# A change to a kernel

A Trainium2 kernel in raw Bass for eight cores. Each change is traced through the code before it is run; then its result is given, and at the end why.

## The inputs

The reference program's inputs, by name, type and shape, before any split over the cores:

~~~text
L0_attn_x: float32 [2, 8192, 1024]
L0_attn_Wq: float32 [1024, 1024]
L0_attn_bq: float32 [1024]
L0_attn_Wk: float32 [1024, 1024]
L0_attn_bk: float32 [1024]
L0_attn_We: float32 [16, 200, 20]
L0_attn_Wr: float32 [16, 200, 20]
L0_attn_Wc: float32 [40, 64]
L0_attn_bc: float32 [64]
L0_attn_Wo: float32 [1024, 1024]
L0_attn_bo: float32 [1024]
L0_ffn_w_gate: float32 [2816, 1024]
L0_ffn_w_up: float32 [2816, 1024]
L0_ffn_w_down: float32 [1024, 2816]
L1_attn_Wi: float32 [1024, 1024]
L1_attn_Wf: float32 [1024, 1024]
L1_attn_Wg: float32 [1024, 1024]
L1_attn_conv_i: float32 [1024, 4]
L1_attn_conv_f: float32 [1024, 4]
L1_attn_g_norm_weight: float32 [1024]
L1_attn_Wo: float32 [1024, 1024]
L1_ffn_We: float32 [8, 1024, 1024]
L1_ffn_be: float32 [8, 1024]
L1_ffn_Wg: float32 [1024, 8]
L1_ffn_bg: float32 [8]
~~~

## The kernel

This version passes the check below. Parts that the changes do not touch are left out, as marked.

~~~python
import numpy as np
import concourse.bass as bass
import concourse.mybir as mybir
from concourse.alu_op_type import AluOpType
from concourse.bass_utils import run_bass_kernel_spmd
F32 = mybir.dt.float32
BF16 = mybir.dt.bfloat16
AF = mybir.ActivationFunctionType
AX = mybir.AxisListType
ALU = AluOpType
D = 1024
KC = D // 128
H = 16
DKH = 64
LOWR = 20
LEN = 200
LEN2 = LEN - 128
IFF = 2816
ICH = IFF // 128
NEXP = 8
WARM = 128
def _split(total, step):
    out, o = [], 0
    while o < total:
        n = min(step, total - o)
        out.append((o, n))
        o += n
    return out
class P:
    pass
def build_program(T_MAIN):
    TP = WARM + T_MAIN
    NT = TP // 128
    NTM = T_MAIN // 128
    GRA = _split(TP, 512)
    GRM = _split(T_MAIN, 512)
    NSL = _split(IFF, 512)
    nc = bass.Bass("TRN2", target_bir_lowering=False)
    pin = {}
    def din(name, shape):
        pin[name] = nc.dram_tensor(name, list(shape), F32, kind="ExternalInput").ap()
# ... lines 42 to 52 left out
    yout = nc.dram_tensor("y", [T_MAIN, D], F32, kind="ExternalOutput").ap()
    s_scr = nc.dram_tensor("s_scr", [TP, D], F32, kind="Internal").ap()
    x1_scr = nc.dram_tensor("x1_scr", [TP, D], F32, kind="Internal").ap()
    s1_scr = nc.dram_tensor("s1_scr", [T_MAIN, D], F32, kind="Internal").ap()
    wgu_scr = nc.dram_tensor("wgu_scr", [2 * ICH * 128, KC * 128], BF16, kind="Internal").ap()
    wd_scr = nc.dram_tensor("wd_scr", [KC * 128, ICH * 128], BF16, kind="Internal").ap()
    groups = {}
    def alloc(group, name, shape, dtype=F32):
        g = nc.sbuf_tensor(name, list(shape), dtype)
        groups.setdefault(group, []).append(g)
        return g.__enter__()
    def free_group(group):
        for g in reversed(groups.pop(group)):
            g.__exit__(None, None, None)
    sems = {}
    def sm(name):
        if name not in sems:
            sems[name] = nc.semaphore(name).__enter__()
        return sems[name]
    def wt(e, name, v):
        if v > 0:
            e.wait_ge(sm(name), v)
    pp = [nc.psum_tensor("pp%d" % i, [128, 512], F32).__enter__() for i in range(8)]
# ... lines 76 to 85 left out
    bn6 = alloc("all", "ln_bn6", (128, 12))
    mv = alloc("all", "ln_mv", (128, 2))
    var = alloc("all", "ln_var", (128, 1))
    qb = P()
    qb.amax = alloc("B", "q_amax", (128, 64))
    qb.scale = alloc("B", "q_scale", (128, 64))
    qb.v = alloc("B", "q_v", (128, D))
    qb.f1 = alloc("B", "q_f1", (128, D))
    qb.g = alloc("B", "q_g", (128, D))
    qb.sg = alloc("B", "q_sg", (128, D), BF16)
    wst = [alloc("A", "wst%d" % i, (128, D)) for i in range(2)]
    sst = alloc("A", "sst", (128, D))
    wq_sb = alloc("A", "wq_sb", (128, KC * D), BF16)
    wk_sb = alloc("A", "wk_sb", (128, KC * D), BF16)
    wo_sb = alloc("A", "wo_sb", (128, KC * D), BF16)
    ablk = alloc("A", "ablk", (128, KC * 128), BF16)
# ... lines 102 to 105 left out
    wrl_sb = alloc("W1", "wrl_sb", (128, 2 * LOWR), BF16)
    wc_sb = alloc("W1", "wc_sb", (LOWR, 2 * DKH), BF16)
    wet_sb = alloc("W1", "wet_sb", (LOWR, 2 * DKH), BF16)
    free_group("W1")
    QA = 2048
    qa = P()
    qa.amax = alloc("Aq", "qa_amax", (128, QA // 16))
    qa.scale = alloc("Aq", "qa_scale", (128, QA // 16))
    qa.v2 = [alloc("Aq", "qa_v%d" % i, (128, QA)) for i in range(2)]
    qa.f1 = alloc("Aq", "qa_f1", (128, QA))
    qa.g = alloc("Aq", "qa_g", (128, QA))
    qa.sg2 = [alloc("Aq", "qa_sg%d" % i, (128, QA), BF16) for i in range(2)]
    wstA = [alloc("Aq", "wstA%d" % i, (128, QA)) for i in range(2)]
    wqqA = alloc("Aq", "wqqA", (128, QA), BF16)
    recst = [alloc("Aq", "recst%d" % i, (128, 1408), BF16) for i in range(2)]
    GA = 512
    xnT = alloc("A2", "xnT", (128, KC * GA), BF16)
    qnT = alloc("A2", "qnT", (128, KC * GA), BF16)
    knT = alloc("A2", "knT", (128, KC * GA), BF16)
    mT = alloc("A2", "mT", (128, KC * GA), BF16)
    qss = alloc("A2", "qss", (128, H))
# ... lines 127 to 130 left out
    qf = alloc("A2", "qf", (128, D))
# ... lines 132 to 137 left out
    xqbf = alloc("B2", "xqbf", (128, D), BF16)
    tmpf = alloc("B2", "tmpf", (128, D))
# ... lines 140 to 142 left out
    h_sl = alloc("B2", "h_sl", (128, 1024))
# ... lines 144 to 186 left out
    for src, base in (("wg_nat", 0), ("wu_nat", ICH)):
# ... lines 188 to 192 left out
    NJ = len(wjobs)
    def job_width(j):
        return 1408 if wjobs[j][0] == "wd_nat" else 2 * D
    def job_loads(j):
        return sum(1 if wjobs[i][0] == "wd_nat" else 2 for i in range(j % 2, j + 1, 2))
    def job_tx(j):
        return job_loads(j)
    def steps_at(t):
        return [s for s in (2 * t, 2 * t + 1) if s < NJ]
    steps_end = [s for s in range(2 * NT, NJ + 1)]
    def group_of(t):
        return t // 4
    def sst_loads(u):
        return 16 * (u + 1 if u < 4 else 4 + 2 * (u - 3))
    BIAS = [("bq", bq_sb, D), ("bk", bk_sb, D), ("bo", bo_sb, D), ("bgE", bg_sb, NEXP)]
    def seg(j2, c, base, w):
        return j2[:, :].rearrange("p (j c) -> p j c", c=c)[:, :, base:base + w]
    def blocks(ap, c=128):
        return ap.rearrange("p (j c) -> p j c", c=c)
    XB = [xbuf2[:, 0:D], xbuf2[:, D:2 * D], xb4ext[:, 0:D], xb4ext[:, D:2 * D]]
    XD = [xbuf2[:, 0:D], xbuf2[:, D:2 * D], xde[:, 0:D], xde[:, D:2 * D]]
    def meet(e, k, last=None):
        if last is None:
            e.drain().then_inc(sm("meet"), 1)
        e.wait_ge(sm("meet"), 5 * k)
    def sp_program(e):
# ... lines 219 to 221 left out
        for u, (nm, dst, w) in enumerate(BIAS):
            wt(e, "sst_cast", u)
            e.dma_start(out=sst[0:1, 0:w], in_=pin[nm][:]).then_inc(sm("sst_ld"), 16)
        e.dma_start(out=xg_sb[0:128, 0:D], in_=pin["xg"][0:128, :]).then_inc(sm("xg_ld"), 16)
        e.dma_start(out=xg_sb[0:LEN2, D:2 * D], in_=pin["xg"][128:LEN, :]).then_inc(sm("xg_ld"), 16)
# ... lines 227 to 230 left out
        for i in range(2 * H):
            src = pin["WeL"] if i % 2 == 0 else pin["WrL"]
            wt(e, "sst_cast", 5 + i)
            e.dma_start(out=sst[0:128, 0:LOWR], in_=src[i // 2, 0:128, :]).then_inc(sm("sst_ld"), 16)
            e.dma_start(out=sst[0:LEN2, LOWR:2 * LOWR],
                        in_=src[i // 2, 128:LEN, :]).then_inc(sm("sst_ld"), 16)
        e.wait_ge(sm("mwarm_ld"), 16)
        e.wait_ge(sm("bc_ld"), 16)
        meet(e, 1)
        def job_out(j, i, n):
            rp = j % 2
            F = D if n == 2 else 1408
            before = job_tx(j) - n + i
            e.wait_ge(sm("wqq_full"), j + 1)
            wt(e, "rec_st%d" % rp, 16 * before)
            e.dma_start_transpose(blocks(recst[rp][:, 0:F]),
                                  blocks(wqqA[:, F * i:F * (i + 1)])).then_inc(sm("rec_tx%d" % rp), 16)
        def job_outs(j):
            n = 1 if wjobs[j][0] == "wd_nat" else 2
            for i in range(n):
                job_out(j, i, n)
        for t in range(NT):
            ti, g = t % 4, group_of(t)
# ... lines 254 to 259 left out
            wt(e, "k_mm", 2 * (t - 3))
            e.dma_start_transpose(seg(xnT, GA, 128 * ti, 128), blocks(xnbf[:, :])).then_inc(sm("xnT_tx"), 16)
            e.wait_ge(sm("qn_full"), t + 1)
            wt(e, "m_mm", KC * g)
            e.dma_start_transpose(seg(qnT, GA, 128 * ti, 128), blocks(qn_bf[:, :])).then_inc(sm("qnT_tx"), 16)
            e.wait_ge(sm("kn_full"), t + 1)
            e.dma_start_transpose(seg(knT, GA, 128 * ti, 128), blocks(kn_bf[:, :])).then_inc(sm("knT_tx"), 16)
            if ti == 3 or t == NT - 1:
                for t2 in range(4 * g, t + 1):
                    e.wait_ge(sm("s_full"), t2 + 1)
                    e.dma_start(out=s_scr[128 * t2:128 * (t2 + 1), :], in_=qf[:]).then_inc(sm("s_st"), 16)
        for s in steps_end:
            job_outs(s - 1)
        e.wait_ge(sm("s_st"), 16 * NT)
        e.wait_ge(sm("rec_st0"), 16 * job_tx(NJ - 2))
        e.wait_ge(sm("rec_st1"), 16 * job_tx(NJ - 1))
        meet(e, 2)
        for dst, base, nm in ((wgT, 0, "wgT_ld"), (wuT, ICH, "wuT_ld")):
            for sl in range(ICH):
                e.dma_start(out=seg(dst, IFF, 128 * sl, 128),
                            in_=blocks(wgu_scr[128 * (base + sl):128 * (base + sl + 1), :])).then_inc(sm(nm), 16)
        for sl in range(KC):
            e.dma_start(out=seg(wdT, D, 128 * sl, 128),
                        in_=blocks(wd_scr[128 * sl:128 * (sl + 1), :])).then_inc(sm("wdT_ld"), 16)
        def hq_out(t):
            par = t % 2
            for sb in range(3):
                u = 3 * t + sb
                nblk = 8 if sb < 2 else 6
                e.wait_ge(sm("hq_full"), u + 1)
                if sb == 0:
                    wt(e, "d_mm", t - 1)
                e.dma_start_transpose(hqT[:, :].rearrange("p (j c) -> p j c", c=256)[
                    :, 8 * sb:8 * sb + nblk, 128 * par:128 * (par + 1)],
                    blocks(xqbf[:, 0:128 * nblk])).then_inc(sm("hqT_tx%d" % par), 16)
# ... lines 295 to 345 left out
    def act_program(e):
        for c in range(3 * KC):
            src = pin[("Wq", "Wk", "Wo0")[c // KC]]
            wt(e, "wst_cast", c - 1)
            e.dma_start(out=wst[c % 2][:], in_=src[128 * (c % KC):128 * (c % KC + 1), :]).then_inc(
                sm("wst_ld%d" % (c % 2)), 16)
        for i, p in ((0, 128), (1, LEN2)):
            e.wait_ge(sm("lng_var"), i + 1)
            e.activation(out=var[0:p, :], in_=var[0:p, :], func=AF.Sqrt).then_inc(sm("lng_sd"), 1)
        for i in range(2 * H):
            h, half = i // 2, i % 2
# ... lines 357 to 359 left out
            e.activation(out=wet_sb[:, DKH * half:DKH * (half + 1)], in_=pp[0][0:LOWR, 0:DKH],
                         func=AF.Copy).then_inc(sm("wet_full"), 1)
            blk = ablk if half == 0 else bblk
            j = h // 2
            e.wait_ge(sm("ab_mm"), i + 1)
            e.wait_ge(sm("fill"), 4)
            e.activation(out=blk[64 * par:64 * (par + 1), 128 * j + 64 * par:128 * j + 64 * (par + 1)],
                         in_=pp[1][64 * par:64 * (par + 1), 0:DKH], func=AF.Copy).then_inc(sm("ab_full"), 1)
        meet(e, 1)
        def job_in(j):
            par, F = j % 2, job_width(j)
            wt(e, "wsgn", j - 1)
            if wjobs[j][0] == "wd_nat":
                _, sl, half = wjobs[j]
                e.dma_start(out=wstA[par][:, 0:F],
                            in_=pin["wd_nat"][128 * sl:128 * (sl + 1), 1408 * half:1408 * (half + 1)]).then_inc(
                    sm("wstA_ld%d" % par), 16)
            else:
                src, _, sls = wjobs[j]
                for i, sl in enumerate(sls):
                    e.dma_start(out=wstA[par][:, D * i:D * (i + 1)],
                                in_=pin[src][128 * sl:128 * (sl + 1), :]).then_inc(sm("wstA_ld%d" % par), 16)
            e.wait_ge(sm("wstA_ld%d" % par), 16 * job_loads(j))
            wt(e, "wqq_full", j - 1)
            e.activation(out=qa.v2[par][:, 0:F], in_=wstA[par][:, 0:F], func=AF.Abs).then_inc(sm("wabs"), 1)
            e.activation(out=qa.sg2[par][:, 0:F], in_=wstA[par][:, 0:F], func=AF.Sign).then_inc(sm("wsgn"), 1)
        def job_store(j):
            rp = j % 2
            if wjobs[j][0] == "wd_nat":
                _, sl, half = wjobs[j]
                e.wait_ge(sm("rec_tx%d" % rp), 16 * job_tx(j))
                e.dma_start(out=wd_scr[128 * sl:128 * (sl + 1), 1408 * half:1408 * (half + 1)],
                            in_=recst[rp][:, 0:1408]).then_inc(sm("rec_st%d" % rp), 16)
            else:
                _, base, sls = wjobs[j]
                for i, sl in enumerate(sls):
                    e.wait_ge(sm("rec_tx%d" % rp), 16 * (job_tx(j) - 1 + i))
                    e.dma_start(out=wgu_scr[128 * (base + sl):128 * (base + sl + 1), :],
                                in_=recst[rp][:, 0:D]).then_inc(sm("rec_st%d" % rp), 16)
        for t in range(NT):
            ti, g = t % 4, group_of(t)
            for s in steps_at(t):
                job_in(s)
                if s > 0:
                    job_store(s - 1)
            e.wait_ge(sm("ln0_var"), t + 1)
            e.activation(out=var[:, :], in_=var[:, :], func=AF.Sqrt).then_inc(sm("ln0_sd"), 1)
            for n in range(2):
                e.wait_ge(sm("q_mm"), 2 * t + n + 1)
                if t > 0:
                    e.wait_ge(sm("kn_full"), t)
                if ti == 0 and t > 0:
                    e.wait_ge(sm("s_st"), 16 * t)
                e.activation(out=qf[:, 512 * n:512 * (n + 1)], in_=pp[n][:], func=AF.Copy).then_inc(sm("qf_full"), 1)
            e.wait_ge(sm("q_ss"), t + 1)
            e.activation(out=qrv[:], in_=qss[:], func=AF.Sqrt).then_inc(sm("q_sd"), 1)
            for n in range(2):
                e.wait_ge(sm("k_mm"), 2 * t + n + 1)
                e.wait_ge(sm("qn_full"), t + 1)
                e.activation(out=qf[:, 512 * n:512 * (n + 1)], in_=pp[2 + n][:], func=AF.Copy).then_inc(sm("kf_full"), 1)
            e.wait_ge(sm("k_ss"), t + 1)
            e.activation(out=qrv[:], in_=qss[:], func=AF.Sqrt).then_inc(sm("k_sd"), 1)
            if ti == 3 or t == NT - 1:
                for t2 in range(4 * g, t + 1):
                    for n in range(2):
# ... lines 425 to 429 left out
                        ins = e.activation(out=qf[:, 512 * n:512 * (n + 1)], in_=pp[5 + n][:], func=AF.Copy)
                        if n == 1:
                            ins.then_inc(sm("s_full"), 1)
                        else:
                            ins.then_inc(sm("s_half"), 1)
        for s in steps_end:
            if s < NJ:
                job_in(s)
            job_store(s - 1)
        meet(e, 2)
        def gu_out(t):
            for sb in range(3):
                sls = NSL[2 * sb:2 * sb + 2]
                u = 3 * t + sb
                for si, (so, sn) in enumerate(sls):
                    e.wait_ge(sm("gu_mm"), u + 1)
                    if u > 0:
                        e.wait_ge(sm("hv"), u)
                        e.wait_ge(sm("hs"), u)
                    e.activation(out=h_sl[:, 512 * si:512 * si + sn], in_=pp[si][:, 0:sn],
                                 func=AF.Silu).then_inc(sm("h_silu"), 1)
                w = sum(sn for _, sn in sls)
                e.wait_ge(sm("h_full"), 2 * (u + 1))
                wt(e, "q_done", 1 + t + 1 + u if t < NT - 1 else NT + u)
                e.activation(out=qb.v[:, 0:w], in_=h_sl[:, 0:w], func=AF.Abs).then_inc(sm("hv"), 1)
                e.activation(out=qb.sg[:, 0:w], in_=h_sl[:, 0:w], func=AF.Sign).then_inc(sm("hs"), 1)
        def d_out(t):
            for n in range(2):
                e.wait_ge(sm("d_mm"), t + 1)
                if t > 0:
                    e.wait_ge(sm("x1_mul"), t)
                e.activation(out=g_t[:, 512 * n:512 * (n + 1)], in_=pp[6 + n][:], func=AF.Silu).then_inc(sm("g_full"), 1)
        for t in range(NT):
            e.wait_ge(sm("xn32_full"), t + 1)
            if t > 0:
                e.wait_ge(sm("q_done"), t + 3 * max(t - 1, 0))
            e.activation(out=qb.v[:, :], in_=tmpf[:], func=AF.Abs).then_inc(sm("xv"), 1)
            e.activation(out=qb.sg[:, :], in_=tmpf[:], func=AF.Sign).then_inc(sm("xs"), 1)
            if t >= 1:
                gu_out(t - 1)
            if t >= 2:
                d_out(t - 2)
        gu_out(NT - 1)
        d_out(NT - 2)
# ... lines 474 to 485 left out
        for t in range(NT):
            e.wait_ge(sm("ln1_var"), t + 1)
            e.activation(out=var[:, :], in_=var[:, :], func=AF.Sqrt).then_inc(sm("ln1_sd"), 1)
        for tm in range(NTM):
            zs = z_sb[:, NEXP * tm:NEXP * (tm + 1)]
            e.wait_ge(sm("z_mm"), tm + 1)
            e.activation(out=zs, in_=pp[3][:, 0:NEXP], func=AF.Copy).then_inc(sm("z_full"), 1)
            e.wait_ge(sm("znm"), tm + 1)
            e.wait_ge(sm("alp_ge"), tm + 1)
            e.activation(out=zscr[:], in_=zs, func=AF.Exp, bias=znm[:, 0:1], scale=1.0).then_inc(sm("z_exp"), 1)
            e.wait_ge(sm("zdf"), tm + 1)
            e.activation(out=zm2[:], in_=zm2[:], func=AF.Exp).then_inc(sm("z_exp2"), 1)
        def wim_ld(m, wi):
            c = 3 * m + wi
            src = pin[("Wi", "Wf", "Wgr")[wi]][:, 128 * m:128 * (m + 1)].rearrange("(a p) c -> p a c", p=128)
            if c < 2:
                e.wait_ge(sm("wg1_cast"), KC - 1 + c)
            else:
                e.wait_ge(sm("wim_cast"), c - 1)
            e.dma_start(out=blocks(wstC[c % 2][:, :]), in_=src).then_inc(sm("wstC_ld%d" % (c % 2)), 16)
        for m in range(KC):
            for wi in range(3):
# ... lines 508 to 543 left out
    def dve_program(e):
# ... lines 545 to 549 left out
        for u, (nm, dst, w) in enumerate(BIAS):
# ... lines 551 to 556 left out
        e.wait_ge(sm("sst_ld"), sst_loads(4))
        e.tensor_copy(out=wc_sb[:], in_=sst[0:LOWR, 0:2 * DKH]).then_inc(sm("sst_cast"), 1)
        stat = [0]
        def ln_stats(x, p, slot, nm, i):
            a, b = ln_ab[0:p, 2 * slot:2 * slot + 1], ln_ab[0:p, 2 * slot + 1:2 * slot + 2]
            e.bn_stats(out=bn6[0:p, 0:6], in_=x[:, 0:512]).then_inc(sm("ln_bn"), 1)
            e.bn_stats(out=bn6[0:p, 6:12], in_=x[:, 512:D]).then_inc(sm("ln_bn"), 1)
            stat[0] += 1
            e.wait_ge(sm("ln_bn"), 2 * stat[0])
            e.bn_aggr(out=mv[0:p, :], in_=bn6[0:p, 0:12]).then_inc(sm("ln_mv"), 1)
            e.wait_ge(sm("ln_mv"), stat[0])
            e.tensor_scalar(out=var[0:p, :], in0=mv[0:p, 1:2], scalar1=1e-5, scalar2=None,
                            op0=ALU.add).then_inc(sm(nm + "_var"), 1)
            e.wait_ge(sm(nm + "_sd"), i + 1)
            e.reciprocal(out=a, in_=var[0:p, :]).then_inc(sm("ln_a"), 1)
            e.wait_ge(sm("ln_a"), stat[0])
            e.scalar_tensor_tensor(out=b, in0=mv[0:p, 0:1], scalar=-1.0, in1=a,
                                   op0=ALU.mult, op1=ALU.mult).then_inc(sm("ln_b"), 1)
            e.wait_ge(sm("ln_b"), stat[0])
            return a, b
        for i, p in ((0, 128), (1, LEN2)):
# ... lines 578 to 580 left out
            e.tensor_scalar(out=xng_sb[0:p, D * i:D * (i + 1)], in0=x, scalar1=a, scalar2=b,
                            op0=ALU.mult, op1=ALU.add).then_inc(sm("xng_full"), 1)
        for i in range(2 * H):
            dst = wel_sb if i % 2 == 0 else wrl_sb
            e.wait_ge(sm("sst_ld"), sst_loads(5 + i))
            wt(e, "we_mm", i - 1)
            e.tensor_copy(out=dst[:], in_=sst[0:128, 0:2 * LOWR]).then_inc(sm("sst_cast"), 1)
        meet(e, 1)
        step = [0]
        def inc(ins):
            ins.then_inc(sm("q_step"), 1)
            step[0] += 1
        def quant(q, v, sg, out, F, done):
            nb = F // 16
            v3 = blocks(v, 16)
            inc(e.tensor_reduce(out=q.amax[:, 0:nb], in_=v3, axis=AX.X, op=ALU.max))
            e.wait_ge(sm("q_step"), step[0])
            inc(e.tensor_scalar(out=q.scale[:, 0:nb], in0=q.amax[:, 0:nb], scalar1=1.0 / 6.0, scalar2=1e-12,
                                op0=ALU.mult, op1=ALU.max))
            e.wait_ge(sm("q_step"), step[0])
            inc(e.reciprocal(out=q.amax[:, 0:nb], in_=q.scale[:, 0:nb]))
            e.wait_ge(sm("q_step"), step[0])
            inc(e.tensor_tensor(out=v3, in0=v3, in1=q.amax[:, 0:nb].unsqueeze(2).broadcast_to([128, nb, 16]),
                                op=ALU.mult))
            e.wait_ge(sm("q_step"), step[0])
            inc(e.tensor_scalar(out=q.g[:, 0:F], in0=v, scalar1=5.0, scalar2=2.0, op0=ALU.is_gt, op1=ALU.mult))
            for thr in (2.5, 3.5):
                e.wait_ge(sm("q_step"), step[0])
                inc(e.scalar_tensor_tensor(out=q.g[:, 0:F], in0=v, scalar=thr, in1=q.g[:, 0:F],
                                           op0=ALU.is_gt, op1=ALU.add))
            inc(e.tensor_scalar(out=q.f1[:, 0:F], in0=v, scalar1=0.25, scalar2=None, op0=ALU.is_gt))
            for thr in (0.75, 1.25, 1.75):
                e.wait_ge(sm("q_step"), step[0])
                inc(e.scalar_tensor_tensor(out=q.f1[:, 0:F], in0=v, scalar=thr, in1=q.f1[:, 0:F],
                                           op0=ALU.is_gt, op1=ALU.add))
            e.wait_ge(sm("q_step"), step[0])
            inc(e.scalar_tensor_tensor(out=q.g[:, 0:F], in0=q.f1[:, 0:F], scalar=0.5, in1=q.g[:, 0:F],
                                       op0=ALU.mult, op1=ALU.add))
            e.wait_ge(sm("q_step"), step[0])
            inc(e.tensor_tensor(out=q.g[:, 0:F], in0=q.g[:, 0:F], in1=sg, op=ALU.mult))
            e.wait_ge(sm("q_step"), step[0])
            e.tensor_tensor(out=blocks(out, 16), in0=blocks(q.g[:, 0:F], 16),
                            in1=q.scale[:, 0:nb].unsqueeze(2).broadcast_to([128, nb, 16]),
                            op=ALU.mult).then_inc(sm(done), 1)
        def job_quant(j):
            par, F = j % 2, job_width(j)
            e.wait_ge(sm("wabs"), j + 1)
            e.wait_ge(sm("wsgn"), j + 1)
            for rp in range(2):
                if j - 1 - rp >= 0:
                    jj = j - 1 - rp
                    e.wait_ge(sm("rec_tx%d" % (jj % 2)), 16 * job_tx(jj))
            quant(qa, qa.v2[par][:, 0:F], qa.sg2[par][:, 0:F], wqqA[:, 0:F], F, "wqq_full")
        def l2norm(t, dst, nm, full):
            inc(e.tensor_tensor(out=qb.v[:], in0=qf[:], in1=qf[:], op=ALU.mult))
            e.wait_ge(sm("q_step"), step[0])
            if nm == "k":
                e.wait_ge(sm("q_sd"), t + 1)
            e.tensor_reduce(out=qss[:], in_=blocks(qb.v[:, :], DKH), axis=AX.X, op=ALU.add).then_inc(sm(nm + "_ss"), 1)
            e.wait_ge(sm(nm + "_sd"), t + 1)
            inc(e.tensor_scalar(out=qrv[:], in0=qrv[:], scalar1=1e-12, scalar2=None, op0=ALU.max))
            e.wait_ge(sm("q_step"), step[0])
            inc(e.reciprocal(out=qrv[:], in_=qrv[:]))
            e.wait_ge(sm("q_step"), step[0])
            wt(e, nm + "nT_tx", 16 * t)
            e.tensor_tensor(out=blocks(dst[:, :], DKH), in0=blocks(qf[:, :], DKH),
                            in1=qrv[:, :].unsqueeze(2).broadcast_to([128, H, DKH]),
                            op=ALU.mult).then_inc(sm(full), 1)
        for t in range(NT):
            ti, g = t % 4, group_of(t)
            for s in steps_at(t):
                if s > 0:
                    job_quant(s - 1)
            e.wait_ge(sm("x_ld%d" % (t % 2)), 16 * (t // 2 + 1))
            a, b = ln_stats(XB[t % 2], 128, t, "ln0", t)
            wt(e, "xnT_tx", 16 * t)
            e.tensor_scalar(out=xnbf[:], in0=XB[t % 2], scalar1=a, scalar2=b,
                            op0=ALU.mult, op1=ALU.add).then_inc(sm("xnbf_full"), 1)
            e.wait_ge(sm("qf_full"), 2 * (t + 1))
            l2norm(t, qn_bf, "q", "qn_full")
            e.wait_ge(sm("kf_full"), 2 * (t + 1))
            l2norm(t, kn_bf, "k", "kn_full")
            if ti == 3 or t == NT - 1:
                gn = 128 * (ti + 1)
                for jj in range(KC):
                    e.wait_ge(sm("m_mm"), KC * g + jj + 1)
                    if g > 0:
                        e.wait_ge(sm("s_mm"), 8 * g)
                    e.tensor_scalar(out=mT[:, GA * jj:GA * jj + gn], in0=pp[4][:, 0:gn], scalar1=bc_sb[:, 0:1],
                                    scalar2=None, op0=ALU.add).then_inc(sm("mT_full"), 1)
        for s in steps_end:
            job_quant(s - 1)
        meet(e, 2)
        def gu_quant(t):
            for sb in range(3):
                sls = NSL[2 * sb:2 * sb + 2]
                u = 3 * t + sb
                w = sum(sn for _, sn in sls)
                for si, (so, sn) in enumerate(sls):
                    e.wait_ge(sm("h_silu"), 2 * u + si + 1)
                    e.tensor_tensor(out=h_sl[:, 512 * si:512 * si + sn], in0=h_sl[:, 512 * si:512 * si + sn],
                                    in1=pp[2 + si][:, 0:sn], op=ALU.mult).then_inc(sm("h_full"), 1)
                e.wait_ge(sm("hv"), u + 1)
                e.wait_ge(sm("hs"), u + 1)
                nx = min(t + 2, NT)
                for par in range(2):
                    e.wait_ge(sm("xqT_tx%d" % par), 16 * ((nx + 1 - par) // 2))
                if sb > 0:
                    e.wait_ge(sm("hqT_tx%d" % (t % 2)), 16 * (3 * (t // 2) + sb))
                elif t > 0:
                    e.wait_ge(sm("hqT_tx%d" % ((t - 1) % 2)), 16 * 3 * ((t - 1) // 2 + 1))
                quant(qb, qb.v[:, 0:w], qb.sg[:, 0:w], xqbf[:, 0:w], w, "hq_full")
                e.wait_ge(sm("hq_full"), u + 1)
                e.sem_inc(sm("q_done"), 1)
        for t in range(NT):
            e.wait_ge(sm("xb_ld%d" % (t % 4)), 16 * (t // 4 + 1))
            if t > 0:
                e.wait_ge(sm("xs"), t)
            e.tensor_scalar(out=tmpf[:], in0=XB[t % 4], scalar1=ln_ab[:, 2 * t:2 * t + 1],
                            scalar2=ln_ab[:, 2 * t + 1:2 * t + 2], op0=ALU.mult, op1=ALU.add).then_inc(sm("xn32_full"), 1)
            e.wait_ge(sm("xv"), t + 1)
            e.wait_ge(sm("xs"), t + 1)
            if t >= 2:
                e.wait_ge(sm("hqT_tx%d" % (t % 2)), 16 * 3 * ((t - 2) // 2 + 1))
            elif t == 1:
                e.wait_ge(sm("xqT_tx0"), 16)
            quant(qb, qb.v[:, :], qb.sg[:, :], xqbf[:, :], D, "xq_full")
            e.wait_ge(sm("xq_full"), t + 1)
            e.sem_inc(sm("q_done"), 1)
            if t >= 1:
                gu_quant(t - 1)
        gu_quant(NT - 1)
        meet(e, 3)
        for c in range(KC):
            e.wait_ge(sm("wstC_ld%d" % (c % 2)), 16 * (c // 2 + 1))
# ... lines 716 to 719 left out
        for t in range(NT):
# ... lines 721 to 723 left out
            e.tensor_scalar(out=xnbf_c[:], in0=XB[t % 2], scalar1=a, scalar2=b,
                            op0=ALU.mult, op1=ALU.add).then_inc(sm("xnc_full"), 1)
        for tm in range(NTM):
            zs = z_sb[:, NEXP * tm:NEXP * (tm + 1)]
# ... lines 728 to 731 left out
            inc(e.tensor_reduce(out=zm1[:], in_=zs, axis=AX.X, op=ALU.max))
            e.wait_ge(sm("q_step"), step[0])
            inc(e.tensor_scalar(out=zscr[:], in0=zs, scalar1=zm1[:, 0:1], scalar2=-1e30,
                                op0=ALU.is_ge, op1=ALU.mult))
            e.wait_ge(sm("q_step"), step[0])
            inc(e.tensor_tensor(out=zscr[:], in0=zscr[:], in1=zs, op=ALU.add))
            e.wait_ge(sm("q_step"), step[0])
            inc(e.tensor_reduce(out=zm2[:], in_=zscr[:], axis=AX.X, op=ALU.max))
            e.wait_ge(sm("q_step"), step[0])
            e.tensor_scalar(out=als, in0=zs, scalar1=zm2[:, 0:1], scalar2=None, op0=ALU.is_ge).then_inc(sm("alp_ge"), 1)
            e.tensor_scalar(out=znm[:], in0=zm1[:], scalar1=-1.0, scalar2=None, op0=ALU.mult).then_inc(sm("znm"), 1)
            e.tensor_tensor(out=zm2[:], in0=zm2[:], in1=zm1[:], op=ALU.subtract).then_inc(sm("zdf"), 1)
            e.wait_ge(sm("z_exp2"), tm + 1)
            inc(e.tensor_scalar(out=zm2[:], in0=zm2[:], scalar1=1.0, scalar2=None, op0=ALU.add))
            e.wait_ge(sm("q_step"), step[0])
            inc(e.reciprocal(out=zm2[:], in_=zm2[:]))
            e.wait_ge(sm("z_exp"), tm + 1)
            e.wait_ge(sm("alp_ge"), tm + 1)
            inc(e.tensor_tensor(out=als, in0=als, in1=zscr[:], op=ALU.mult))
            e.wait_ge(sm("q_step"), step[0])
            e.tensor_scalar_mul(out=als, in0=als, scalar1=zm2[:, 0:1]).then_inc(sm("alpha"), 1)
        e.memset(sqacc[:], 0.0).then_inc(sm("sq_zero"), 1)
# ... lines 754 to 895 left out
        def proj(out, bias, lhs, w, n, done):
            e.matmul(out[:], ones1[:], bias[0:1, 512 * n:512 * (n + 1)], start=True, stop=False)
            for k in range(KC):
                ins = e.matmul(out[:], lhs(k), w[:, D * k + 512 * n:D * k + 512 * (n + 1)],
                               start=False, stop=(k == KC - 1))
            ins.then_inc(sm(done), 1)
# ... lines 902 to 904 left out
            def xl(k):
                return xnT[:, GA * k + 128 * ti:GA * k + 128 * (ti + 1)]
# ... lines 907 to 925 left out
                    def ml(k):
                        return mT[:, GA * k + 128 * tj:GA * k + 128 * (tj + 1)]
# ... lines 928 to 950 left out
        def down(t):
            par = t % 2
            e.wait_ge(sm("hqT_tx%d" % par), 16 * 3 * (t // 2 + 1))
            e.wait_ge(sm("wdT_ld"), 16 * KC)
            wt(e, "g_full", 2 * t)
            for k in range(ICH):
                for n in range(2):
                    ins = e.matmul(pp[6 + n][:], hqT[:, 256 * k + 128 * par:256 * k + 128 * (par + 1)],
                                   wdT[:, D * k + 512 * n:D * k + 512 * (n + 1)],
                                   start=(k == 0), stop=(k == ICH - 1))
            ins.then_inc(sm("d_mm"), 1)
# ... lines 962 to 1039 left out
def _host_stage(inputs, T_MAIN, L):
    x = np.asarray(inputs["L0_attn_x"], dtype=np.float32)
    B = x.shape[0]
    idx = np.linspace(0.0, L - 1, LEN).astype(np.int32)
    def chan(a, w):
        return np.ascontiguousarray(a.reshape(KC, 128, w).transpose(1, 0, 2).reshape(128, KC * w))
    f32 = {k: np.asarray(v, np.float32) for k, v in inputs.items()}
    shared = {
# ... lines 1048 to 1051 left out
        "bc": np.tile(f32["L0_attn_bc"], 2).reshape(128, 1),
# ... lines 1053 to 1076 left out
def kernel(**inputs):
    T_MAIN, L = 2048, 8192
    in_maps, B, per_b = _host_stage(inputs, T_MAIN, L)
    nc = build_program(T_MAIN)
    res = run_bass_kernel_spmd(nc, in_maps, core_ids=list(range(B * per_b)))
    shards = [np.asarray(r["y"]) for r in res.results]
    return np.stack([np.concatenate(shards[b * per_b:(b + 1) * per_b], axis=0)
                     for b in range(B)], axis=0)
~~~

## The check

Each version is built for the chip and then run in the instruction-level simulator with its race detector on. The run must end, and the outputs must be finite and agree with the reference within bounds. A version can fail by a data race, a semaphore race, a deadlock, NaN or inf, wrong values, a read of memory that it has not written, or a refusal by the build. The simulator fills memory that was never written with NaN and refuses most reads of bytes that still belong to an earlier tile. The race detector takes semaphore waits and drains, with what follows from them, as order. Queue order serves between TensorE's matmuls and transposes, except in the row-tile case below; on another engine it does not order a compute instruction's write after an earlier compute instruction's read, whatever the distance. It also counts as data races, when nothing orders them, two engines on one PSUM bank and 32-partition quadrant, reads included; two matmuls from different row tiles of one tiling mode into one bank and quadrant; and two Pool instructions in which different Q7 cores both read or both write the same 16 partitions, the cores being counted from each operand's start partition. A wait on an engine's compute instruction covers its earlier compute instructions. Most reads of SBUF or PSUM bytes last written under another tensor's name are refused, padding included.

## Change 1, to the kernel above

~~~diff
--- before.py
+++ after.py
@@ -19,6 +19,9 @@
 ICH = IFF // 128
 NEXP = 8
 WARM = 128
+SIXTH = float(np.float32(1.0 / 6.0) * np.float32(1.0 + 2.0 ** -22))
+BIGK = 2.0 ** 22
+BIGMIN = 1.2 * 2.0 ** 22
 def _split(total, step):
     out, o = [], 0
     while o < total:
@@ -89,10 +92,10 @@
     qb = P()
     qb.amax = alloc("B", "q_amax", (128, 64))
     qb.scale = alloc("B", "q_scale", (128, 64))
-    qb.v = alloc("B", "q_v", (128, D))
-    qb.f1 = alloc("B", "q_f1", (128, D))
-    qb.g = alloc("B", "q_g", (128, D))
-    qb.sg = alloc("B", "q_sg", (128, D), BF16)
+    qb.xn = alloc("B", "q_xn", (128, D))
+    qb.t = alloc("B", "q_t", (128, D))
+    qb.big = alloc("B", "q_big", (128, D), BF16)
+    qb.nr = alloc("B", "q_nr", (128, D), BF16)
     wst = [alloc("A", "wst%d" % i, (128, D)) for i in range(2)]
     sst = alloc("A", "sst", (128, D))
     wq_sb = alloc("A", "wq_sb", (128, KC * D), BF16)
@@ -109,15 +112,19 @@
     free_group("W1")
     QA = 2048
     qa = P()
-    qa.amax = alloc("Aq", "qa_amax", (128, QA // 16))
-    qa.scale = alloc("Aq", "qa_scale", (128, QA // 16))
-    qa.v2 = [alloc("Aq", "qa_v%d" % i, (128, QA)) for i in range(2)]
-    qa.f1 = alloc("Aq", "qa_f1", (128, QA))
-    qa.g = alloc("Aq", "qa_g", (128, QA))
-    qa.sg2 = [alloc("Aq", "qa_sg%d" % i, (128, QA), BF16) for i in range(2)]
+    qa2 = []
+    for i in range(2):
+        qa = P()
+        qa.amax = alloc("Aq", "qa_amax%d" % i, (128, QA // 16))
+        qa.scale = alloc("Aq", "qa_scale%d" % i, (128, QA // 16))
+        qa.xn = alloc("Aq", "qa_xn%d" % i, (128, QA))
+        qa.big = alloc("Aq", "qa_big%d" % i, (128, QA), BF16)
+        qa2.append(qa)
+    qa_t = alloc("Aq", "qa_t", (128, QA))
+    qa_nr = alloc("Aq", "qa_nr", (128, QA), BF16)
     wstA = [alloc("Aq", "wstA%d" % i, (128, QA)) for i in range(2)]
-    wqqA = alloc("Aq", "wqqA", (128, QA), BF16)
-    recst = [alloc("Aq", "recst%d" % i, (128, 1408), BF16) for i in range(2)]
+    wqqA = [alloc("Aq", "wqqA%d" % i, (128, QA), BF16) for i in range(2)]
+    recst = [alloc("Aq", "recst%d" % i, (128, QA), BF16) for i in range(2)]
     GA = 512
     xnT = alloc("A2", "xnT", (128, KC * GA), BF16)
     qnT = alloc("A2", "qnT", (128, KC * GA), BF16)
@@ -240,11 +247,10 @@
         def job_out(j, i, n):
             rp = j % 2
             F = D if n == 2 else 1408
-            before = job_tx(j) - n + i
             e.wait_ge(sm("wqq_full"), j + 1)
-            wt(e, "rec_st%d" % rp, 16 * before)
-            e.dma_start_transpose(blocks(recst[rp][:, 0:F]),
-                                  blocks(wqqA[:, F * i:F * (i + 1)])).then_inc(sm("rec_tx%d" % rp), 16)
+            wt(e, "rec_st%d" % rp, 16 * (job_tx(j) - n))
+            e.dma_start_transpose(blocks(recst[rp][:, F * i:F * (i + 1)]),
+                                  blocks(wqqA[rp][:, F * i:F * (i + 1)])).then_inc(sm("rec_tx%d" % rp), 16)
         def job_outs(j):
             n = 1 if wjobs[j][0] == "wd_nat" else 2
             for i in range(n):
@@ -366,9 +372,9 @@
             e.activation(out=blk[64 * par:64 * (par + 1), 128 * j + 64 * par:128 * j + 64 * (par + 1)],
                          in_=pp[1][64 * par:64 * (par + 1), 0:DKH], func=AF.Copy).then_inc(sm("ab_full"), 1)
         meet(e, 1)
-        def job_in(j):
+        def job_load(j):
             par, F = j % 2, job_width(j)
-            wt(e, "wsgn", j - 1)
+            wt(e, "w_norm", j - 1)
             if wjobs[j][0] == "wd_nat":
                 _, sl, half = wjobs[j]
                 e.dma_start(out=wstA[par][:, 0:F],
@@ -379,10 +385,12 @@
                 for i, sl in enumerate(sls):
                     e.dma_start(out=wstA[par][:, D * i:D * (i + 1)],
                                 in_=pin[src][128 * sl:128 * (sl + 1), :]).then_inc(sm("wstA_ld%d" % par), 16)
-            e.wait_ge(sm("wstA_ld%d" % par), 16 * job_loads(j))
+        def job_big(j):
+            par, F = j % 2, job_width(j)
+            e.wait_ge(sm("w_norm"), j + 1)
             wt(e, "wqq_full", j - 1)
-            e.activation(out=qa.v2[par][:, 0:F], in_=wstA[par][:, 0:F], func=AF.Abs).then_inc(sm("wabs"), 1)
-            e.activation(out=qa.sg2[par][:, 0:F], in_=wstA[par][:, 0:F], func=AF.Sign).then_inc(sm("wsgn"), 1)
+            e.activation(out=qa2[par].big[:, 0:F], in_=qa2[par].xn[:, 0:F], func=AF.Abs,
+                         scale=BIGK).then_inc(sm("w_big"), 1)
         def job_store(j):
             rp = j % 2
             if wjobs[j][0] == "wd_nat":
@@ -395,13 +403,20 @@
                 for i, sl in enumerate(sls):
                     e.wait_ge(sm("rec_tx%d" % rp), 16 * (job_tx(j) - 1 + i))
                     e.dma_start(out=wgu_scr[128 * (base + sl):128 * (base + sl + 1), :],
-                                in_=recst[rp][:, 0:D]).then_inc(sm("rec_st%d" % rp), 16)
+                                in_=recst[rp][:, D * i:D * (i + 1)]).then_inc(sm("rec_st%d" % rp), 16)
+        def job_step(s):
+            if s < NJ:
+                job_big(s)
+            if s + 2 < NJ:
+                job_load(s + 2)
+            if s >= 2:
+                job_store(s - 2)
+        job_load(0)
+        job_load(1)
         for t in range(NT):
             ti, g = t % 4, group_of(t)
             for s in steps_at(t):
-                job_in(s)
-                if s > 0:
-                    job_store(s - 1)
+                job_step(s)
             e.wait_ge(sm("ln0_var"), t + 1)
             e.activation(out=var[:, :], in_=var[:, :], func=AF.Sqrt).then_inc(sm("ln0_sd"), 1)
             for n in range(2):
@@ -433,9 +448,8 @@
                         else:
                             ins.then_inc(sm("s_half"), 1)
         for s in steps_end:
-            if s < NJ:
-                job_in(s)
-            job_store(s - 1)
+            job_step(s)
+        job_store(NJ - 1)
         meet(e, 2)
         def gu_out(t):
             for sb in range(3):
@@ -444,15 +458,13 @@
                 for si, (so, sn) in enumerate(sls):
                     e.wait_ge(sm("gu_mm"), u + 1)
                     if u > 0:
-                        e.wait_ge(sm("hv"), u)
-                        e.wait_ge(sm("hs"), u)
+                        e.wait_ge(sm("h_norm"), 2 * u)
                     e.activation(out=h_sl[:, 512 * si:512 * si + sn], in_=pp[si][:, 0:sn],
                                  func=AF.Silu).then_inc(sm("h_silu"), 1)
-                w = sum(sn for _, sn in sls)
-                e.wait_ge(sm("h_full"), 2 * (u + 1))
-                wt(e, "q_done", 1 + t + 1 + u if t < NT - 1 else NT + u)
-                e.activation(out=qb.v[:, 0:w], in_=h_sl[:, 0:w], func=AF.Abs).then_inc(sm("hv"), 1)
-                e.activation(out=qb.sg[:, 0:w], in_=h_sl[:, 0:w], func=AF.Sign).then_inc(sm("hs"), 1)
+                for si, (so, sn) in enumerate(sls):
+                    e.wait_ge(sm("h_norm"), 2 * u + si + 1)
+                    e.activation(out=qb.big[:, 512 * si:512 * si + sn], in_=qb.xn[:, 512 * si:512 * si + sn],
+                                 func=AF.Abs, scale=BIGK).then_inc(sm("h_big"), 1)
         def d_out(t):
             for n in range(2):
                 e.wait_ge(sm("d_mm"), t + 1)
@@ -460,11 +472,10 @@
                     e.wait_ge(sm("x1_mul"), t)
                 e.activation(out=g_t[:, 512 * n:512 * (n + 1)], in_=pp[6 + n][:], func=AF.Silu).then_inc(sm("g_full"), 1)
         for t in range(NT):
-            e.wait_ge(sm("xn32_full"), t + 1)
-            if t > 0:
-                e.wait_ge(sm("q_done"), t + 3 * max(t - 1, 0))
-            e.activation(out=qb.v[:, :], in_=tmpf[:], func=AF.Abs).then_inc(sm("xv"), 1)
-            e.activation(out=qb.sg[:, :], in_=tmpf[:], func=AF.Sign).then_inc(sm("xs"), 1)
+            for si in range(2):
+                e.wait_ge(sm("x_norm"), 2 * t + si + 1)
+                e.activation(out=qb.big[:, 512 * si:512 * (si + 1)], in_=qb.xn[:, 512 * si:512 * (si + 1)],
+                             func=AF.Abs, scale=BIGK).then_inc(sm("x_big"), 1)
             if t >= 1:
                 gu_out(t - 1)
             if t >= 2:
@@ -590,53 +601,56 @@
         def inc(ins):
             ins.then_inc(sm("q_step"), 1)
             step[0] += 1
-        def quant(q, v, sg, out, F, done):
-            nb = F // 16
-            v3 = blocks(v, 16)
-            inc(e.tensor_reduce(out=q.amax[:, 0:nb], in_=v3, axis=AX.X, op=ALU.max))
-            e.wait_ge(sm("q_step"), step[0])
-            inc(e.tensor_scalar(out=q.scale[:, 0:nb], in0=q.amax[:, 0:nb], scalar1=1.0 / 6.0, scalar2=1e-12,
-                                op0=ALU.mult, op1=ALU.max))
-            e.wait_ge(sm("q_step"), step[0])
-            inc(e.reciprocal(out=q.amax[:, 0:nb], in_=q.scale[:, 0:nb]))
-            e.wait_ge(sm("q_step"), step[0])
-            inc(e.tensor_tensor(out=v3, in0=v3, in1=q.amax[:, 0:nb].unsqueeze(2).broadcast_to([128, nb, 16]),
-                                op=ALU.mult))
-            e.wait_ge(sm("q_step"), step[0])
-            inc(e.tensor_scalar(out=q.g[:, 0:F], in0=v, scalar1=5.0, scalar2=2.0, op0=ALU.is_gt, op1=ALU.mult))
-            for thr in (2.5, 3.5):
-                e.wait_ge(sm("q_step"), step[0])
-                inc(e.scalar_tensor_tensor(out=q.g[:, 0:F], in0=v, scalar=thr, in1=q.g[:, 0:F],
-                                           op0=ALU.is_gt, op1=ALU.add))
-            inc(e.tensor_scalar(out=q.f1[:, 0:F], in0=v, scalar1=0.25, scalar2=None, op0=ALU.is_gt))
-            for thr in (0.75, 1.25, 1.75):
-                e.wait_ge(sm("q_step"), step[0])
-                inc(e.scalar_tensor_tensor(out=q.f1[:, 0:F], in0=v, scalar=thr, in1=q.f1[:, 0:F],
-                                           op0=ALU.is_gt, op1=ALU.add))
-            e.wait_ge(sm("q_step"), step[0])
-            inc(e.scalar_tensor_tensor(out=q.g[:, 0:F], in0=q.f1[:, 0:F], scalar=0.5, in1=q.g[:, 0:F],
-                                       op0=ALU.mult, op1=ALU.add))
-            e.wait_ge(sm("q_step"), step[0])
-            inc(e.tensor_tensor(out=q.g[:, 0:F], in0=q.g[:, 0:F], in1=sg, op=ALU.mult))
-            e.wait_ge(sm("q_step"), step[0])
-            e.tensor_tensor(out=blocks(out, 16), in0=blocks(q.g[:, 0:F], 16),
-                            in1=q.scale[:, 0:nb].unsqueeze(2).broadcast_to([128, nb, 16]),
-                            op=ALU.mult).then_inc(sm(done), 1)
-        def job_quant(j):
+        def quant_norm(q, src, parts, done):
+            for o, n in parts:
+                inc(e.tensor_reduce(out=q.amax[:, o // 16:(o + n) // 16], in_=blocks(src[:, o:o + n], 16), axis=AX.X,
+                                    op=ALU.max, apply_absolute_value=True))
+            F = parts[-1][0] + parts[-1][1]
+            e.wait_ge(sm("q_step"), step[0])
+            inc(e.tensor_scalar(out=q.scale[:, 0:F // 16], in0=q.amax[:, 0:F // 16], scalar1=-SIXTH, scalar2=-1e-12,
+                                op0=ALU.mult, op1=ALU.min))
+            e.wait_ge(sm("q_step"), step[0])
+            inc(e.reciprocal(out=q.amax[:, 0:F // 16], in_=q.scale[:, 0:F // 16]))
+            e.wait_ge(sm("q_step"), step[0])
+            for o, n in parts:
+                e.tensor_tensor(out=blocks(q.xn[:, o:o + n], 16), in0=blocks(src[:, o:o + n], 16),
+                                in1=q.amax[:, o // 16:(o + n) // 16].unsqueeze(2).broadcast_to([128, n // 16, 16]),
+                                op=ALU.mult).then_inc(sm(done), 1)
+        def quant_round(q, t, nr, out, parts, big, first, done):
+            for i, (o, n) in enumerate(parts):
+                e.wait_ge(sm(big), first + i + 1)
+                inc(e.scalar_tensor_tensor(out=t[:, o:o + n], in0=q.big[:, o:o + n], scalar=BIGMIN,
+                                           in1=q.xn[:, o:o + n], op0=ALU.max, op1=ALU.subtract))
+            for i, (o, n) in enumerate(parts):
+                e.wait_ge(sm("q_step"), step[0] - len(parts) + 1)
+                inc(e.scalar_tensor_tensor(out=nr[:, o:o + n], in0=q.big[:, o:o + n], scalar=BIGMIN,
+                                           in1=t[:, o:o + n], op0=ALU.max, op1=ALU.subtract))
+            for i, (o, n) in enumerate(parts):
+                e.wait_ge(sm("q_step"), step[0] - len(parts) + i + 1)
+                ins = e.tensor_tensor(out=blocks(out[:, o:o + n], 16), in0=blocks(nr[:, o:o + n], 16),
+                                      in1=q.scale[:, o // 16:(o + n) // 16].unsqueeze(2).broadcast_to([128, n // 16, 16]),
+                                      op=ALU.mult)
+            ins.then_inc(sm(done), 1)
+        def job_norm(j):
             par, F = j % 2, job_width(j)
-            e.wait_ge(sm("wabs"), j + 1)
-            e.wait_ge(sm("wsgn"), j + 1)
-            for rp in range(2):
-                if j - 1 - rp >= 0:
-                    jj = j - 1 - rp
-                    e.wait_ge(sm("rec_tx%d" % (jj % 2)), 16 * job_tx(jj))
-            quant(qa, qa.v2[par][:, 0:F], qa.sg2[par][:, 0:F], wqqA[:, 0:F], F, "wqq_full")
+            e.wait_ge(sm("wstA_ld%d" % par), 16 * job_loads(j))
+            quant_norm(qa2[par], wstA[par], [(0, F)], "w_norm")
+        def job_round(j):
+            par, F = j % 2, job_width(j)
+            if j >= 2:
+                e.wait_ge(sm("rec_tx%d" % par), 16 * job_tx(j - 2))
+            quant_round(qa2[par], qa_t, qa_nr, wqqA[par], [(0, F)], "w_big", j, "wqq_full")
+        def job_step(s):
+            if s < NJ:
+                job_norm(s)
+            if s > 0:
+                job_round(s - 1)
         def l2norm(t, dst, nm, full):
-            inc(e.tensor_tensor(out=qb.v[:], in0=qf[:], in1=qf[:], op=ALU.mult))
+            inc(e.tensor_tensor(out=qb.t[:], in0=qf[:], in1=qf[:], op=ALU.mult))
             e.wait_ge(sm("q_step"), step[0])
             if nm == "k":
                 e.wait_ge(sm("q_sd"), t + 1)
-            e.tensor_reduce(out=qss[:], in_=blocks(qb.v[:, :], DKH), axis=AX.X, op=ALU.add).then_inc(sm(nm + "_ss"), 1)
+            e.tensor_reduce(out=qss[:], in_=blocks(qb.t[:, :], DKH), axis=AX.X, op=ALU.add).then_inc(sm(nm + "_ss"), 1)
             e.wait_ge(sm(nm + "_sd"), t + 1)
             inc(e.tensor_scalar(out=qrv[:], in0=qrv[:], scalar1=1e-12, scalar2=None, op0=ALU.max))
             e.wait_ge(sm("q_step"), step[0])
@@ -649,8 +663,7 @@
         for t in range(NT):
             ti, g = t % 4, group_of(t)
             for s in steps_at(t):
-                if s > 0:
-                    job_quant(s - 1)
+                job_step(s)
             e.wait_ge(sm("x_ld%d" % (t % 2)), 16 * (t // 2 + 1))
             a, b = ln_stats(XB[t % 2], 128, t, "ln0", t)
             wt(e, "xnT_tx", 16 * t)
@@ -669,19 +682,19 @@
                     e.tensor_scalar(out=mT[:, GA * jj:GA * jj + gn], in0=pp[4][:, 0:gn], scalar1=bc_sb[:, 0:1],
                                     scalar2=None, op0=ALU.add).then_inc(sm("mT_full"), 1)
         for s in steps_end:
-            job_quant(s - 1)
+            job_step(s)
         meet(e, 2)
         def gu_quant(t):
             for sb in range(3):
                 sls = NSL[2 * sb:2 * sb + 2]
                 u = 3 * t + sb
-                w = sum(sn for _, sn in sls)
                 for si, (so, sn) in enumerate(sls):
                     e.wait_ge(sm("h_silu"), 2 * u + si + 1)
                     e.tensor_tensor(out=h_sl[:, 512 * si:512 * si + sn], in0=h_sl[:, 512 * si:512 * si + sn],
                                     in1=pp[2 + si][:, 0:sn], op=ALU.mult).then_inc(sm("h_full"), 1)
-                e.wait_ge(sm("hv"), u + 1)
-                e.wait_ge(sm("hs"), u + 1)
+                e.wait_ge(sm("h_full"), 2 * (u + 1))
+                parts = [(512 * si, sn) for si, (so, sn) in enumerate(sls)]
+                quant_norm(qb, h_sl, parts, "h_norm")
                 nx = min(t + 2, NT)
                 for par in range(2):
                     e.wait_ge(sm("xqT_tx%d" % par), 16 * ((nx + 1 - par) // 2))
@@ -689,24 +702,19 @@
                     e.wait_ge(sm("hqT_tx%d" % (t % 2)), 16 * (3 * (t // 2) + sb))
                 elif t > 0:
                     e.wait_ge(sm("hqT_tx%d" % ((t - 1) % 2)), 16 * 3 * ((t - 1) // 2 + 1))
-                quant(qb, qb.v[:, 0:w], qb.sg[:, 0:w], xqbf[:, 0:w], w, "hq_full")
-                e.wait_ge(sm("hq_full"), u + 1)
-                e.sem_inc(sm("q_done"), 1)
+                quant_round(qb, qb.t, qb.nr, xqbf, parts, "h_big", 2 * u, "hq_full")
         for t in range(NT):
             e.wait_ge(sm("xb_ld%d" % (t % 4)), 16 * (t // 4 + 1))
-            if t > 0:
-                e.wait_ge(sm("xs"), t)
             e.tensor_scalar(out=tmpf[:], in0=XB[t % 4], scalar1=ln_ab[:, 2 * t:2 * t + 1],
                             scalar2=ln_ab[:, 2 * t + 1:2 * t + 2], op0=ALU.mult, op1=ALU.add).then_inc(sm("xn32_full"), 1)
-            e.wait_ge(sm("xv"), t + 1)
-            e.wait_ge(sm("xs"), t + 1)
+            e.wait_ge(sm("xn32_full"), t + 1)
+            parts = [(0, 512), (512, 512)]
+            quant_norm(qb, tmpf, parts, "x_norm")
             if t >= 2:
                 e.wait_ge(sm("hqT_tx%d" % (t % 2)), 16 * 3 * ((t - 2) // 2 + 1))
             elif t == 1:
                 e.wait_ge(sm("xqT_tx0"), 16)
-            quant(qb, qb.v[:, :], qb.sg[:, :], xqbf[:, :], D, "xq_full")
-            e.wait_ge(sm("xq_full"), t + 1)
-            e.sem_inc(sm("q_done"), 1)
+            quant_round(qb, qb.t, qb.nr, xqbf, parts, "x_big", 2 * t, "xq_full")
             if t >= 1:
                 gu_quant(t - 1)
         gu_quant(NT - 1)
~~~

### Trace

1. The diff in order.
   - Constants SIXTH, BIGK, BIGMIN are added.
   - Group B: q_v, q_f1, q_g, q_sg become q_xn, q_t (fp32), q_big, q_nr (bf16).
   - Group Aq: amax, scale, xn, big and wqqA in two slots; one qa_t, one qa_nr; recst widened from 1408 to 2048.
   - SP `job_out`: the rec_st threshold, halves of recst, wqqA[rp].
   - ACT: `job_in` split into `job_load` and `job_big`; `job_store` reads half i; `job_step` order; two loads ahead.
   - ACT phase B: Abs with scale into qb.big; semaphores h_norm, h_big, x_norm, x_big replace hv, hs, xv, xs, q_done.
   - DVE: `quant` becomes `quant_norm` and `quant_round`; `job_step`; l2norm uses qb.t.

2. Space. Old Aq bytes per partition: 512+512+16384+8192+8192+8192+16384+4096+5632 = 68096. New: 2048+16384+8192+8192+4096+16384+8192+8192 = 71680, so +3584. Group B falls by 2048. The net growth is 1536 bytes and the full total cannot be formed, since allocations are left out. Operands are SBUF for ACT and DVE, starting at partition 0, with element-aligned offsets.

3. Does the rounding give the levels 0, 0.5, 1, 1.5, 2, 3, 4, 6? xn is x divided by a negative scale. M = max(big, BIGMIN) lies in [2^22, 2^23) for |x| below about 2, where the fp32 spacing is 0.5; from 2 to 4 the spacing is 1; from 4 to 6 it is 2. t = M − xn rounds there, nr = M − t recovers the rounded xn, and the negative scale restores the sign. With |x| = 1.998, bf16 makes M = 2^23, and both neighbouring spacings give 2. The levels match; each nr is exact in bf16.

4. Are the q_step waits in `quant_round` right? Take two parts and step S on entry. Pass one raises the count to S+2. Pass two, i=0, waits S+2−2+1 = S+1; i=1 waits S+3−2+1 = S+2. Pass three starts at S+4 and waits S+3, then S+4. With one part: S+1, then S+2. Each wait covers the part being read.

5. Could the next `quant_norm` overwrite q.scale while pass three still reads it, now that the hq_full waits are gone? The scale write follows `e.wait_ge(sm("q_step"), step[0])`, met by the reduce issued after pass three. A wait on an engine's compute instruction covers its earlier compute instructions, so that closes. The amax write by the reduce follows the norm multiply; `quant_round` had waited on big, which ACT raised only after the norm semaphore. The xn write has the same chain for ACT's read, and q_step for DVE's read.

6. ACT's write of qb.big against DVE's earlier reads: ACT waits h_norm 2u+si+1 or x_norm 2t+si+1, raised by DVE instructions later than the previous round. Covered. h_sl for u+1 is written by Silu after h_norm 2(u+1), that is after both norm parts of u. tmpf for t+1 is rewritten after DVE waited x_big 2t+2, which needs x_norm 2t+2. For qa, `job_big(j)` waits wqq_full j−1, so round j−2 has finished with big. `job_load(j)` waits w_norm j−1, so norm j−2 has read wstA.

7. Does the pipeline deadlock? There are 22 paired gate/up jobs and 16 down jobs by the widths, so NJ would be 38, NT is 17, steps_at runs 0 to 33 and steps_end 34 to 38. At step s, DVE norm(s) needs the load issued at ACT step s−2; round(s−1) needs w_big from ACT step s−1; ACT store(s−2) needs transposes that need round(s−2), done at DVE step s−1. At s=38 ACT only stores job 36, then `job_store(NJ - 1)` stores 37. No cycle shows in the printed lines; the SP lines calling job_outs in the tile loop, and the gate_up and pool_program waits, are left out.

8. Now rec_tx and rec_st. Before the change `before = job_tx(j) - n + i`. For job 0, n=2 and job_tx=2: the second transpose waited rec_st0 at 16, so the store of half 0, itself after rec_tx0 at 16, had ended. Only one transpose per semaphore was in flight. Now both wait `16 * (job_tx(j) - n)`, which is 0 for job 0, and SP issues i=0 and i=1 back to back, both incrementing rec_tx0 by 16.

9. What does ACT wait for? `e.wait_ge(sm("rec_tx%d" % rp), 16 * (job_tx(j) - 1 + i))` for job 0, i=0, is rec_tx0 at 16, with up to 32 in flight. Does 16 identify the first transpose? The Trainium skill's DMA page says the engines of a DMA finish independently, that completion is not FIFO per issuing engine, and that two DMAs in flight on one semaphore let early completions of the later one fill the count. So 16 can be reached by increments of transpose 1 mixed with those of transpose 0. Nothing printed waits between the two issues: `wqq_full` at j+1 is already met for both, and rec_st asks the same value twice. The suspicion holds.

10. Consequence: the store of half 0 reads `recst[rp][:, 0:D]` possibly before transpose 0 has landed, so an unordered DRAM store of those bytes follows from the same fault. A middle job, j=10, has job_tx = 12: SP waits rec_st0 at 160 twice, then ACT waits rec_tx0 at 176, while the two increments take it from 160 to 192. Every paired job repeats this partial wait. Job 37, a down job, has n=1 and waits the total, so it is clean. DVE's `rec_tx` wait asks for job_tx(j−2), a total, and is clean too.

11. Are the other multi-DMA waits of this kind? wstA_ld is waited at `16 * job_loads(j)`, the whole sum. rec_st is waited at totals with both stores done. Parity semaphores keep neighbouring jobs apart. Only the i=0 wait in `job_store` asks for a partial count with two DMAs open.

12. Weighing. The rounding, DVE ordering and job pipeline close on the lines above. The one fault is the partial rec_tx wait, first met at ACT step 2 in job_store(0), and structural on every schedule, since two unordered increments can both meet it. The data race on recst is its effect. The forecast is that the run is refused for a semaphore race on rec_tx0. The remaining doubt is whether the detector takes transposes on one queue as ordered.

Verdict before the run: it fails with a semaphore race (chance of passing: 17 in 100).

### Result

The version failed with a semaphore race.

~~~text
SemaphoreRace: Activation (I-1274) waits for semaphore $116 rec_tx1 >= 16, which can be met by SP (I-173) (incremented it to 16) and also by SP (I-175) (incremented it to 32): on hardware the wait may pass after either.
~~~

## Trying a fix

Step 9 named this partial wait on rec_tx0; the message shows the one for job 1. Activation I-1274 is the i=0 wait, rec_tx1 >= 16; SP I-173 and I-175 are the two open transposes. The store must wait for the job's total, 32 here.

~~~diff
--- before.py
+++ after.py
@@ -402,5 +402,5 @@
                 _, base, sls = wjobs[j]
                 for i, sl in enumerate(sls):
-                    e.wait_ge(sm("rec_tx%d" % rp), 16 * (job_tx(j) - 1 + i))
+                    e.wait_ge(sm("rec_tx%d" % rp), 16 * job_tx(j))
                     e.dma_start(out=wgu_scr[128 * (base + sl):128 * (base + sl + 1), :],
                                 in_=recst[rp][:, D * i:D * (i + 1)]).then_inc(sm("rec_st%d" % rp), 16)
~~~

Both stores of a paired job now wait for both transposes, so no partial count remains. The next transposes on that parity follow rec_st, hence this wait. Neither transpose waits for a store of its own job, so no cycle arises, and no space changes. The remaining risk is a fault in left-out lines or in the phase B rounding that the first stop hid; the printed DVE and ACT chains close. Chance of passing: 88 in 100.

The patched version passed the check.

The run confirms that the whole-count wait removes the reported race and the check finds no second fault behind it; the patched version was not run on a chip. The patch cures the fault: both transposes have landed before either store. It gives up the overlap of the first half's store with the second transpose. A semaphore for each half, with its own count, would be another place to mend.

## Why change 1 failed

The rule is in the Trainium skill's DMA page: a DMA's engines finish independently, and when two DMAs in flight share a semaphore, the later one's early completions can fill the count. Before the change, SP held the second transpose for the first half's store on rec_st, and that store had waited for the first transpose. By that page a chip could be harmed too: the store could copy bytes of the first half that had not landed. Not run on a chip.

The trace in hindsight. Step 9 decided it, building on SP's changed threshold in step 8: that one no longer depends on i, ACT's still does. Step 10's job 10 recounts correctly.

Step 12's forecast of rec_tx0, "first met at ACT step 2 in job_store(0)", missed the reported place: the message names rec_tx1, whose wait for 16 is in `job_store(1)`, ACT step 3. Job 0 has the same partial wait on rec_tx0, but was not the one reported; the printed lines do not show why.

Step 7's job counts and its freedom from deadlock rested in part on left-out lines; the patched version's run ended without a deadlock. The doubt at the end of step 12, about transposes on one queue, is settled for the two in the message: the detector does not take the increments of I-173 and I-175 as ordered. The patched version's pass also bears out the conclusions of steps 3 to 6 under the simulator.

To carry over. When a change lets two DMAs that raise one semaphore be in flight together, check every wait on that semaphore: one for more than the count reached before them, but less than the count that they all reach together, does not tell which of them has landed.
